# A change to a kernel

A Trainium2 kernel in raw Bass. Each change is traced through the code before it is run; then its result is given, and at the end why.

## The inputs

From the reference program:

~~~python
kernel_name = 'mk_seq_preln_d1_jaxref_r4_15a2a5'
~~~

The reference program's inputs, by name, type and shape:

~~~text
L0_attn_hidden_states: float32 [4, 1024, 512]
L0_attn_Wq: float32 [512, 2048]
L0_attn_Wk: float32 [512, 2048]
L0_attn_Wv: float32 [512, 2048]
L0_attn_conv_q: float32 [2048, 4]
L0_attn_conv_k: float32 [2048, 4]
L0_attn_conv_v: float32 [2048, 4]
L0_attn_Wf1: float32 [512, 128]
L0_attn_Wf2: float32 [128, 128]
L0_attn_Wb: float32 [512, 16]
L0_attn_A_log: float32 [16]
L0_attn_dt_bias: float32 [128]
L0_attn_Wg: float32 [512, 2048]
L0_attn_bg: float32 [2048]
L0_attn_norm_w: float32 [128]
L0_attn_Wo: float32 [2048, 512]
L0_ffn_gate_W: float32 [6, 512]
L0_ffn_W1: float32 [6, 512, 352]
L0_ffn_b1: float32 [6, 352]
L0_ffn_W2: float32 [6, 352, 512]
L0_ffn_b2: float32 [6, 512]
~~~

## The kernel

This version passes the check below. Parts that the changes do not touch are left out, as marked.

~~~python
from contextlib import ExitStack
import concourse.bass as bass
from concourse import mybir
P = 128
F32 = mybir.dt.float32
F32R = mybir.dt.float32r
I32 = mybir.dt.int32
U32 = mybir.dt.uint32
ALU = mybir.AluOpType
ACT = mybir.ActivationFunctionType
AX_X = mybir.AxisListType.X
class Step:
    def __init__(self, par_a=None, a=None, ja=None, a_first=False, par_m=None, m=None, jm=None, m_first=False,
                 par_b=None, b=None, h=None, j=None, ends=False, odd=None):
        self.odd = odd
        self.par_a, self.a, self.ja, self.a_first = par_a, a, ja, a_first
        self.par_m, self.m, self.jm, self.m_first = par_m, m, jm, m_first
        self.par_b, self.b, self.h, self.j, self.ends = par_b, b, h, j, ends
class Signal:
    def __init__(self, sem, per):
        self.sem, self.per = sem, per
    def at(self, unit, k):
        return unit * self.per + k
def wait_apart(eng, sem, value, passed):
    eng.wait_ge(sem, value)
    eng.sem_inc(passed, 1)
def preln_delta_moe(nc, x, Wq, Wk, Wv, conv_q, conv_k, conv_v, Wf1, Wf2, Wb, A_log, dt_bias, Wg, bg,
                    norm_w, Wo, gate_W, W1, b1, W2, b2, out):
    B, T, D = x.shape
    H = A_log.shape[0]
    HC = Wq.shape[1]
    NG = Wf2.shape[1] // H
    GG = P // NG
    KC = D // P
    J = T // P
    UC = B * P
    TAPS = conv_q.shape[1]
    HALO = TAPS - 1
    LEVELS = 7
    SCALE = float(P) ** -0.5
    L2_EPS, LN_EPS = 1e-6, 1e-5
    E, _, FF = W1.shape
    FCH = [(0, 128), (128, 128), (256, FF - 256)]
    NF = len(FCH)
    assert HC == H * P and UC == 512 and H * NG == P and H % 2 == 0 and J % 2 == 0 and J > 2 and 256 < FF <= 384
    GRAIN = 2.0 ** 46
    assert 1 << LEVELS == P
    PRODUCTS = [(2 * UC - (2 * UC >> l), UC >> l) for l in range(LEVELS + 1)]
    PC = PRODUCTS[-1][0] + PRODUCTS[-1][1]
    y_scratch = nc.dram_tensor("y_scratch", [J, B, P, H, P], F32, kind="Internal").ap()
    beta_scratch = nc.dram_tensor("beta_scratch", [H, J, UC], F32, kind="Internal").ap()
    decay_scratch = nc.dram_tensor("decay_scratch", [H, NG, J, PC], F32, kind="Internal").ap()
    with ExitStack() as whole:
        bank = [whole.enter_context(nc.psum_tensor(f"bank{i}", [P, 512], F32)) for i in range(8)]
        ident = whole.enter_context(nc.sbuf_tensor("ident", [P, P], F32))
        ones = whole.enter_context(nc.sbuf_tensor("ones", [P, P], F32))
        ln_eps = whole.enter_context(nc.sbuf_tensor("ln_eps", [P, 1], F32))
# ... lines 58 to 61 left out
def attention(nc, ctx, env):
# ... lines 63 to 65 left out
    (B, T, D, H, NG, GG, KC, J, UC, TAPS, HALO, LEVELS, SCALE, L2_EPS, LN_EPS, GRAIN, PRODUCTS, PC) = (env[n] for n in (
        "B", "T", "D", "H", "NG", "GG", "KC", "J", "UC", "TAPS", "HALO", "LEVELS", "SCALE", "L2_EPS", "LN_EPS", "GRAIN",
        "PRODUCTS", "PC"))
    y_scratch, beta_scratch, decay_scratch = env["y_scratch"], env["beta_scratch"], env["decay_scratch"]
    bank, ident, ones, ln_eps = env["bank"], env["ident"], env["ones"], env["ln_eps"]
    def sb(name, shape, dt=F32):
        return ctx.enter_context(nc.sbuf_tensor(name, shape, dt))
    def sem(name):
        return ctx.enter_context(nc.semaphore(name))
    def signal(name, per):
        return Signal(sem(name), per)
# ... lines 77 to 85 left out
    ZI = sb("ZI", [P, LEVELS - 1, UC], F32R)
    norm_w_col = sb("norm_w_col", [P, 1])
    l2_eps = sb("l2_eps", [P, 1])
    with ExitStack() as c0:
        def sb0(name, shape, dt=F32):
            return c0.enter_context(nc.sbuf_tensor(name, shape, dt))
        def sem0(name):
            return c0.enter_context(nc.semaphore(name))
# ... lines 94 to 138 left out
        NCONST = 5 + NG
        ATANH = [2.0 / n for n in range(1, 16, 2)]
        SP_STEPS = 4 + len(ATANH)
# ... lines 142 to 155 left out
            def store(j):
                sp.wait_ge(beta_steps, j * 2 + 2)
                sp.dma_start(beta_scratch[:, bass.ds(j, 1), :].rearrange("h a c -> h (a c)"),
                             b_out[:]).then_inc(scratch_stored, 16)
                sp.wait_ge(products_ready, j * LEVELS + LEVELS)
                sp.dma_start(decay_scratch.rearrange("h g j c -> (h g) j c")[:, bass.ds(j, 1), :]
                             .rearrange("h a c -> h (a c)"), decay[:]).then_inc(scratch_stored, 16)
# ... lines 163 to 241 left out
                def chained(k, ins):
                    ins.then_inc(sp_vec_steps, 1)
                    dve.wait_ge(sp_vec_steps, n + k)
# ... lines 245 to 265 left out
        def _(act):
# ... lines 267 to 271 left out
            def inverse_std(j):
                act.wait_ge(ln_steps, j * 4 + 2)
                nc.scalar.activation(log_var[:], mv[:, :, 1], ACT.Ln, bias=ln_eps[:, 0:1]).then_inc(ln_steps, 1)
                act.wait_ge(ln_steps, j * 4 + 3)
                nc.scalar.activation(rstd[:], log_var[:], ACT.Exp, scale=-0.5).then_inc(ln_steps, 1)
            def chunk(j, first):
                for k in range(KC):
                    act.wait_ge(x_transposed, j * KC + (k + 1))
                    nc.scalar.activation(xT[:, k, bass.ds(j * UC, UC)], bank[k][:], ACT.Copy).then_inc(xT_ready, 1)
                act.wait_ge(beta_logits_done, j + 1)
                if not first:
                    act.wait_ge(beta_steps, j * 2 - 1)
                nc.scalar.activation(b_exp[:], bank[5][0:H, :], ACT.Exp, scale=-1.0).then_inc(beta_exp_ready, 1)
                act.wait_ge(f1_done, j + 1)
                nc.scalar.activation(f1_sb[:], bank[4][:], ACT.Copy).then_inc(f1_ready, 1)
                if not first:
                    decays(j - 1)
# ... lines 289 to 292 left out
                act.wait_ge(sp_act_steps, j * 2 + 2)
                nc.scalar.activation(z_exp[:], z_abs[:], ACT.Exp, scale=-1.0).then_inc(z_exp_ready, 1)
            def decays(j):
                act.wait_ge(softplus_ready, j + 1)
                act.wait_ge(scratch_stored, j * 32 + 32)
                nc.scalar.activation(decay[:, 0:UC], softplus[:], ACT.Exp, scale=rate_col[:, 0:1]).then_inc(decay_ready, 1)
            inverse_std(0)
            chunk(0, True)
# ... lines 301 to 331 left out
    weights = [sb(f"weights{p}", [P, 4, KC, P]) for p in range(2)]
    taps = [sb(f"taps{p}", [P, 3, TAPS]) for p in range(2)]
    bg_col = [sb(f"bg_col{p}", [P, 1]) for p in range(2)]
    pre = sb("pre", [P, 3, B, HALO + P])
    conv = sb("conv", [P, 3, B, P])
    silu = sb("silu", [P, 2, UC])
    v_u = sb("v_u", [P, UC])
# ... lines 339 to 346 left out
    KQ = sb("KQ", [P, 2, UC])
    KQ_scan = sb("KQ_scan", [P, 2, UC])
    KR = sb("KR", [P, UC])
    X = sb("X", [P, UC], F32R)
# ... lines 351 to 362 left out
    HEAD_LOADS = 8
    REFINEMENTS = 2
# ... lines 365 to 373 left out
    diag_done = signal("diag_done", 1)
    level_done = signal("level_done", LEVELS)
    z_done = signal("z_done", LEVELS - 1)
    x_done = signal("x_done", LEVELS - 1)
    t_done = signal("t_done", LEVELS - 1)
    k_transposed = signal("k_transposed", 1)
    u_done = signal("u_done", 1)
    product_done = signal("product_done", REFINEMENTS)
    correction_done = signal("correction_done", REFINEMENTS)
    o_state_done = signal("o_state_done", 1)
    delta_done = signal("delta_done", 1)
    o_done = signal("o_done", 1)
    s_done = signal("s_done", 1)
    y_sums_done = signal("y_sums_done", 1)
    qk_halo_ready, v_halo_ready = signal("qk_halo_ready", 1), signal("v_halo_ready", 1)
    qk_conv_steps, v_conv_steps = signal("qk_conv_steps", 2 * TAPS), signal("v_conv_steps", TAPS)
    state_ready = signal("state_ready", 1)
    chunk_decay_ready = signal("chunk_decay_ready", 1)
    residual_ready = signal("residual_ready", REFINEMENTS)
    delta_refined = signal("delta_refined", REFINEMENTS)
    hats_ready = signal("hats_ready", 1)
    unit_ready = signal("unit_ready", 1)
    scaled = signal("scaled", LEVELS)
    pairs_ready = signal("pairs_ready", LEVELS + 1)
    t1_ready = signal("t1_ready", 1)
    x1_ready = signal("x1_ready", 1)
    zi_ready = signal("zi_ready", LEVELS - 1)
    yg_ready = signal("yg_ready", 1)
    y_ready = signal("y_ready", 1)
    qk_pre_ready, v_pre_ready = signal("qk_pre_ready", 2), signal("v_pre_ready", 1)
    scan_ready = signal("scan_ready", 1)
    pairs_kept = signal("pairs_kept", 1)
    silu_ready = signal("silu_ready", 2)
    squares_ready = signal("squares_ready", 2)
    v_silu_ready = signal("v_silu_ready", 1)
    sums_taken = signal("sums_taken", 2)
    rnorm_ready = signal("rnorm_ready", 2)
# ... lines 411 to 420 left out
    square_ready = signal("square_ready", 2)
    squares_rest_ready = signal("squares_rest_ready", 2)
    keys_scaled = signal("keys_scaled", LEVELS)
    def wait(eng, sig, unit, k):
        eng.wait_ge(sig.sem, sig.at(unit, k))
    def cols(b):
        return slice(b * P, (b + 1) * P)
    def half_cols(b):
        return slice(b * (P // 2), (b + 1) * (P // 2))
    def halves(ap, l, which):
        if len(ap.shape) == 2:
            return ap.rearrange("p (m two s) -> p m two s", two=2, s=1 << l)[:, :, which, :]
        return ap.rearrange("p k (m two s) -> p k m two s", two=2, s=1 << l)[:, :, :, which, :]
    def products(odd, l):
        at, n = PRODUCTS[l]
        return decay_u[odd][:, at:at + n]
    def by_batch(ap):
        return ap.rearrange("p (b t) -> p b t", b=B)
    def on_each_batch(ap):
        return ap.unsqueeze(1).to_broadcast([P, B, P])
    def walk(eng, step):
        step(Step(par_a=0, a=0, ja=0, a_first=True, odd=0))
        step(Step(par_a=0, a=1, ja=1, par_m=0, m=0, jm=0, m_first=True, odd=1))
        def head(h, par, last):
            with eng.Fori(0, J // 2 - 1) as jj:
                for odd in range(2):
                    j = eng.snap(jj * 2 + odd)
                    b = eng.snap(h * J + j)
                    step(Step(par_a=par, a=b + 2, ja=j + 2, par_m=par, m=b + 1, jm=j + 1, par_b=par, b=b, h=h, j=j, odd=odd))
            b = h * J + (J - 2) if isinstance(h, int) else eng.snap(h * J + (J - 2))
            if last:
                step(Step(par_m=par, m=b + 1, jm=J - 1, par_b=par, b=b, h=h, j=J - 2, odd=0))
                step(Step(par_b=par, b=b + 1, h=h, j=J - 1, ends=True, odd=1))
            else:
                step(Step(par_a=1 - par, a=b + 2, ja=0, a_first=True, par_m=par, m=b + 1, jm=J - 1, par_b=par, b=b, h=h,
                          j=J - 2, odd=0))
                b = b + 1 if isinstance(h, int) else eng.snap(h * J + (J - 1))
                step(Step(par_a=1 - par, a=b + 2, ja=1, par_m=1 - par, m=b + 1, jm=0, m_first=True, par_b=par, b=b, h=h,
                          j=J - 1, ends=True, odd=1))
        with eng.Fori(0, H // 2 - 1) as hp:
            for par in range(2):
                head(hp * 2 + par, par, False)
        head(H - 2, 0, False)
        head(H - 1, 1, True)
    block = ctx.enter_context(nc.Block())
    @block.sync
    def _(sp):
        def load_head(h, par):
            at = bass.ds(h * P, P)
            for m, W in enumerate((Wq, Wk, Wv, Wg)):
                sp.dma_start(weights[par][:, m, :, :], W.rearrange("(k p) n -> p k n", p=P)[:, :, at]) \
                    .then_inc(head_loaded, 16)
            for m, c in enumerate((conv_q, conv_k, conv_v)):
                sp.dma_start(taps[par][:, m, :], c[at, :]).then_inc(head_loaded, 16)
            sp.dma_start(bg_col[par][:], bg.rearrange("(c o) -> c o", o=1)[at, :]).then_inc(head_loaded, 16)
        def load_unit(h, j, odd):
            sp.dma_start(beta_u[:], beta_scratch[bass.ds(h, 1), bass.ds(j, 1), :].rearrange("a b c -> (a b) c")
                         .to_broadcast([P, UC])).then_inc(unit_loaded.sem, 16)
            rows = decay_scratch[bass.ds(h, 1), :, bass.ds(j, 1), :].rearrange("a g b c -> (a g) (b c)")
            sp.dma_start(decay_u[odd][:], rows.unsqueeze(1).to_broadcast([NG, GG, PC])).then_inc(unit_loaded.sem, 16)
        load_head(0, 0)
        load_unit(0, 0, 0)
        def buffers_free(u, first):
            wait_apart(sp, unit_ready.sem, unit_ready.at(u, 1), sp_waits_passed)
            if not first:
                wait_apart(sp, keys_scaled.sem, keys_scaled.at(u - 1, LEVELS), sp_waits_passed)
                wait_apart(sp, chunk_decay_ready.sem, chunk_decay_ready.at(u - 1, 1), sp_waits_passed)
        def head(h, par, last):
            first = isinstance(h, int) and h == 0
            start = 0
# ... lines 491 to 495 left out
                start = 1
            if start < J // 2 - 1:
                with sp.Fori(start, J // 2 - 1) as jj:
                    for odd in range(2):
                        j = sp.snap(jj * 2 + odd)
                        buffers_free(sp.snap(h * J + j), False)
                        load_unit(h, sp.snap(j + 1), 1 - odd)
            at = h * J if isinstance(h, int) else sp.snap(h * J)
            buffers_free(at + J - 2, False)
            load_unit(h, J - 1, 1)
            if not last:
                buffers_free(at + J - 1, False)
                load_unit(h + 1, 0, 0)
        def load_next(h, par):
            wait(sp, gate_ready, h * J - 1, 1)
            wait(sp, v_conv_steps, h * J - 1, TAPS)
            load_head(h + 1, 1 - par)
        sp.wait_ge(head_loaded, 16 * HEAD_LOADS)
        load_head(1, 1)
        head(0, 0, False)
        with sp.Fori(0, H // 2 - 1) as hp:
            load_next(hp * 2 + 1, 1)
            head(hp * 2 + 1, 1, False)
            load_next(hp * 2 + 2, 0)
            head(hp * 2 + 2, 0, False)
        head(H - 1, 1, True)
    @block.tensor
    def _(pe):
        def step(s):
            a, m, b = s.a, s.m, s.b
            def project(w, ks):
                u, par, j, done = (a, s.par_a, s.ja, qk_projected) if w < 2 else \
                    (m, s.par_m, s.jm, (v_projected, gate_projected)[w - 2])
                if u is None:
                    return
                if ks[0] == 0:
                    if w == 0 and s.a_first:
                        pe.wait_ge(head_loaded, a * (16 * HEAD_LOADS // J) + 16 * HEAD_LOADS)
                    if w < 2:
                        if b is not None:
                            wait(pe, v_pre_ready if w == 0 else gate_ready, b, 1)
                        elif m is not None:
                            wait(pe, qk_pre_ready, m, w + 1)
                    elif a is not None:
                        wait(pe, qk_pre_ready, a, w - 1)
                    elif w == 2:
                        wait(pe, v_pre_ready, b, 1)
                    else:
                        wait(pe, gate_ready, b, 1)
                for k in ks:
                    last = nc.tensor.matmul(bank[w % 2][:], weights[par][:, w, k, :], xT[:, k, bass.ds(j * UC, UC)],
                                            start=k == 0, stop=k == KC - 1)
                if ks[-1] == KC - 1:
                    last.then_inc(done.sem, 1)
            def diagonal():
                if m is None:
                    return
                wait(pe, unit_ready, m, 1)
                if b is not None:
                    wait(pe, k_rows_ready, b, 1)
                for i in range(B):
                    last = nc.tensor.matmul(bank[4][:, cols(i)], KR[:, cols(i)], q_hat[:, cols(i)], start=True, stop=True)
                last.then_inc(diag_done.sem, 1)
            def level(l):
                if m is None:
                    return
                if l == 0:
                    wait(pe, unit_ready, m, 1)
                else:
                    wait(pe, scaled, m, l)
                    wait(pe, keys_scaled, m, l)
# ... lines 567 to 572 left out
            def transpose_pairs():
                if m is None:
                    return
                wait(pe, pairs_ready, m, LEVELS + 1)
                pe.wait_ge(state_ready.sem, m + 1)
                for i in range(B):
                    last = nc.tensor.matmul(bank[7][:, cols(i)], pairs[:, 0, cols(i)], ident_r[:], start=True, stop=True)
                last.then_inc(t_done.sem, 1)
            def inverse_z(l):
                if b is None:
                    return
                if l == 1:
                    wait(pe, t1_ready, b, 1)
                else:
                    wait(pe, t_ready, b, l - 1)
                for i in range(B):
                    last = nc.tensor.matmul(bank[5][:, half_cols(i)], pairs[:, l, cols(i)], halves(T_inv[:, cols(i)], l, 0),
                                            start=True, stop=True)
                last.then_inc(z_done.sem, 1)
            def inverse_xt(l):
# ... lines 593 to 607 left out
                last.then_inc(x_done.sem, 1)
            def sums(which):
                if a is None:
                    return
                wait(pe, squares_rest_ready, a, which + 1)
                if which == 1:
                    wait(pe, sums_taken, a, 1)
# ... lines 615 to 621 left out
            def apply_inverse(to):
                for i in range(B):
                    last = nc.tensor.matmul(bank[5][:, cols(i)], X[:, cols(i)], to[:, cols(i)], start=True, stop=True)
                return last
# ... lines 626 to 638 left out
            def correct_by_residual(n):
                if b is None:
                    return
                wait(pe, residual_ready, b, n + 1)
                apply_inverse(residual).then_inc(correction_done.sem, 1)
# ... lines 644 to 670 left out
            if b is not None:
                wait(pe, v_silu_ready, b, 1)
                wait(pe, scan_ready, b, 1)
                for i in range(B):
# ... lines 675 to 721 left out
    @block.vector
    def _(dve):
        dve.sem_inc(state_ready.sem, 1)
        def step(s):
            a, m, b = s.a, s.m, s.b
            def halo(u, first, before, steps, per, rows, ready):
                if u is None:
                    return
                if before is not None:
                    wait(dve, steps, before, per)
                if first:
                    nc.vector.memset(pre[:, rows, :, 0:HALO], 0.0).then_inc(ready.sem, 1)
                else:
                    nc.vector.tensor_copy(pre[:, rows, :, 0:HALO], pre[:, rows, :, P:P + HALO]).then_inc(ready.sem, 1)
            def convolve(w, which=range(TAPS)):
                u, before, par = (a, m, s.par_a) if w < 2 else (m, b, s.par_m)
                if u is None:
                    return
                steps, n = (qk_conv_steps, w * TAPS) if w < 2 else (v_conv_steps, 0)
                if 0 in which:
                    if w < 2:
                        wait(dve, qk_pre_ready, u, w + 1)
                    else:
                        wait(dve, v_pre_ready, u, 1)
                    if before is not None:
                        if w < 2:
                            wait(dve, squares_rest_ready, before, w + 1)
                        else:
                            wait(dve, v_silu_ready, before, 1)
                    nc.vector.tensor_scalar(conv[:, w], pre[:, w, :, 0:P], taps[par][:, w, 0:1], None,
                                            ALU.mult).then_inc(steps.sem, 1)
                for t in which:
                    if t == 0:
                        continue
                    wait(dve, steps, u, n + t)
                    nc.vector.scalar_tensor_tensor(conv[:, w], pre[:, w, :, t:t + P], taps[par][:, w, t:t + 1], conv[:, w],
                                                   ALU.mult, ALU.add).then_inc(steps.sem, 1)
            def scale(l):
                if m is None:
                    return
                wait(dve, level_done, m, l + 1)
                if l == 0:
                    wait(dve, unit_ready, m, 1)
                else:
                    wait(dve, scaled, m, l)
                blocks = UC >> (l + 1)
                pair = products(1 - s.odd, l).rearrange("p (m two) -> p m two", two=2)
                second_halves = halves(KQ[:], l, 1)
                nc.vector.tensor_tensor(second_halves, second_halves,
                                        pair[:, :, 0:1].unsqueeze(1).to_broadcast([P, 2, blocks, 1 << l]),
                                        ALU.mult).then_inc(scaled.sem, 1)
            def keep_diagonal():
                if m is None:
                    return
                wait_apart(dve, diag_done.sem, diag_done.at(m, 1), dve_waits_passed)
                if b is not None:
                    wait_apart(dve, pairs_kept.sem, pairs_kept.at(b, 1), dve_waits_passed)
                nc.vector.copy_predicated(by_batch(all_pairs[:, 1]), on_each_batch(ident[:].bitcast(I32)),
                                          by_batch(bank[4][:])).then_inc(pairs_ready.sem, 1)
            def keep_pairs(l):
# ... lines 782 to 788 left out
                if b is not None:
                    if l == 0:
                        wait(dve, x1_ready, b, 1)
                        wait(dve, t1_ready, b, 1)
                    else:
                        wait(dve, z_done, b, l)
                nc.vector.scalar_tensor_tensor(halves(pairs[:, l], l, 1), src[:, 0], 1.0 / GRAIN, mask, ALU.mult,
                                               ALU.mult).then_inc(pairs_ready.sem, 1)
            def first_inverse():
                if m is None:
                    return
                wait(dve, t_done, m, 1)
                nc.vector.tensor_tensor(T_inv[:], bank[7][:], ident_each[:], ALU.add).then_inc(t1_ready.sem, 1)
            def add_identity_to_z(l):
                if b is None:
                    return
                wait(dve, z_done, b, l)
                nc.vector.tensor_tensor(halves(ZI[:, l - 1], l, 0),
                                        bank[5][:, 0:UC // 2].rearrange("p (m s) -> p m s", s=1 << l),
                                        halves(ident_each[:], l, 0), ALU.add).then_inc(zi_ready.sem, 1)
            def take_residual(n):
                if b is None:
                    return
                wait(dve, product_done, b, n + 1)
                if n == 0:
                    wait(dve, u_kept, b, 1)
                nc.vector.tensor_tensor(residual[:], bank[7][:], U_sb[:], ALU.add).then_inc(residual_ready.sem, 1)
            def correct_delta(n):
                if b is None:
                    return
                wait(dve, correction_done, b, n + 1)
                if n >= 1:
                    wait(dve, delta_refined, b, n)
                nc.vector.tensor_tensor(delta[:], delta[:], bank[5][:], ALU.add).then_inc(delta_refined.sem, 1)
            def unit_inputs():
                if a is None:
                    return
                wait(dve, rnorm_ready, a, 2)
                wait(dve, unit_loaded, a, 32)
                nc.vector.tensor_tensor(k_hat[:], silu[:, 1], rnorm[:, 1], ALU.mult)
                nc.vector.scalar_tensor_tensor(q_hat[:], silu[:, 0], SCALE, rnorm[:, 0], ALU.mult,
                                               ALU.mult).then_inc(hats_ready.sem, 1)
                wait(dve, hats_ready, a, 1)
                if m is not None:
                    wait(dve, k_transposed, m, 1)
                nc.vector.tensor_tensor(KR[:], k_hat[:], beta_u[:], ALU.mult)
                if m is not None:
                    wait(dve, scan_ready, m, 1)
                decay = products(s.odd, 0)
                nc.vector.scalar_tensor_tensor(KQ[:, 0], k_hat[:], -1.0, decay, ALU.mult, ALU.mult)
                nc.vector.tensor_tensor(KQ[:, 1], q_hat[:], decay, ALU.mult).then_inc(unit_ready.sem, 1)
            halo(a, s.a_first, m, qk_conv_steps, 2 * TAPS, slice(0, 2), qk_halo_ready)
            halo(m, s.m_first, b, v_conv_steps, TAPS, slice(2, 3), v_halo_ready)
            add_identity_to_z(1)
            keep_diagonal()
            scale(0)
            keep_pairs(0)
            for l in range(1, LEVELS - 1):
                add_identity_to_z(l + 1)
                scale(l)
                keep_pairs(l)
                if l >= 2:
                    convolve(l // 2 - 1, range(l % 2 * 2, l % 2 * 2 + 2))
            convolve(2, range(2))
            take_residual(0)
            scale(LEVELS - 1)
            correct_delta(0)
            keep_pairs(LEVELS - 1)
            take_residual(1)
            correct_delta(1)
            convolve(2, range(2, TAPS))
            if b is not None:
                wait(dve, o_done, b, 1)
# ... lines 862 to 864 left out
                if s.ends:
                    nc.vector.memset(state[:], 0.0).then_inc(state_ready.sem, 1)
                else:
                    wait(dve, chunk_decay_ready, b, 1)
                    for i in range(B):
# ... lines 870 to 886 left out
    def _(act):
        act.sem_inc(y_stored, 16)
        act.sem_inc(y_sums_free, 1)
        def step(s):
            a, m, b = s.a, s.m, s.b
            def take_projection(w):
                u = a if w < 2 else m
                if u is None:
                    return
                projected, halo_ready, ready, n = (qk_projected, qk_halo_ready, qk_pre_ready, w + 1) if w < 2 else \
                    (v_projected, v_halo_ready, v_pre_ready, 1)
                wait(act, projected, u, n)
                if w != 1:
                    wait(act, halo_ready, u, 1)
                nc.scalar.activation(pre[:, w, :, HALO:HALO + P], by_batch(bank[w % 2][:]),
                                     ACT.Copy).then_inc(ready.sem, 1)
            def silu_squares(w):
                if a is None:
                    return
                wait(act, qk_conv_steps, a, (w + 1) * TAPS)
                if w == 0 and m is not None:
                    wait(act, unit_ready, m, 1)
                nc.scalar.activation(silu[:, w], conv[:, w].rearrange("p b t -> p (b t)"),
                                     ACT.Silu).then_inc(silu_ready.sem, 1)
                wait(act, silu_ready, a, w + 1)
                nc.scalar.activation(squares[:, w], silu[:, w], ACT.Square).then_inc(squares_ready.sem, 1)
            def silu_v():
                if b is None:
                    return
                wait(act, v_conv_steps, b, TAPS)
                nc.scalar.activation(v_u[:], conv[:, 2].rearrange("p b t -> p (b t)"),
                                     ACT.Silu).then_inc(v_silu_ready.sem, 1)
            def silu_gate():
                if b is None:
                    return
                wait(act, gate_projected, b, 1)
                nc.scalar.activation(gate[:], bank[1][:], ACT.Silu, bias=bg_col[s.par_b][:, 0:1]).then_inc(gate_ready.sem, 1)
            def inverse_norm(w):
                if a is None:
                    return
                wait(act, sums_done, a, w + 1)
                if w == 0 and m is not None:
                    wait(act, unit_ready, m, 1)
                nc.scalar.activation(rnorm[:, w], bank[2][:], ACT.Ln, bias=l2_eps[:, 0:1]).then_inc(sums_taken.sem, 1)
                wait(act, sums_taken, a, w + 1)
                nc.scalar.activation(rnorm[:, w], rnorm[:, w], ACT.Exp, scale=-0.5).then_inc(rnorm_ready.sem, 1)
            def take_t(l):
                if b is None:
                    return
                wait(act, t_done, b, l + 1)
                nc.scalar.activation(halves(T_inv[:], l, 0), bank[7][:, 0:UC // 2].rearrange("p (m s) -> p m s", s=1 << l),
                                     ACT.Copy).then_inc(t_ready.sem, 1)
            def take_x(l):
                if b is None:
                    return
                wait(act, x_done, b, l)
                nc.scalar.activation(halves(X[:], l, 1), bank[6][:, 0:UC // 2].rearrange("p (m s) -> p m s", s=1 << l),
                                     ACT.Copy).then_inc(x_ready.sem, 1)
            silu_gate()
            take_projection(0)
            take_t(1)
            take_x(1)
            silu_v()
            take_t(2)
            take_x(2)
            take_projection(1)
            take_t(3)
            take_x(3)
            take_t(4)
            take_x(4)
            silu_squares(0)
            take_t(5)
            take_x(5)
            if b is not None:
                wait(act, u_done, b, 1)
                nc.scalar.activation(U_r[:], bank[7][:], ACT.Copy).then_inc(u_ready.sem, 1)
                nc.scalar.activation(U_sb[:], bank[7][:], ACT.Copy).then_inc(u_kept.sem, 1)
            take_x(6)
            take_projection(2)
            if b is not None:
                wait(act, delta_done, b, 1)
                nc.scalar.activation(delta[:], bank[5][:], ACT.Copy).then_inc(delta_ready.sem, 1)
            silu_squares(1)
            nc.scalar.preload_act_table_set("natural_log_exp_and_others")
            inverse_norm(0)
            inverse_norm(1)
            if m is not None:
                wait(act, scaled, m, LEVELS)
                if b is not None:
                    wait(act, o_state_done, b, 1)
                nc.scalar.activation(KQ_scan[:], KQ[:], ACT.Copy).then_inc(scan_ready.sem, 1)
            if b is not None:
                wait(act, yg_ready, b, 1)
                nc.scalar.activation(y_sq[:], yg[:], ACT.Square).then_inc(y_sq_ready.sem, 1)
            if m is not None:
                wait(act, k_transposed, m, 1)
                if b is not None:
                    wait(act, s_done, b, 1)
                nc.scalar.activation(k_rows[:], bank[4][:], ACT.Copy).then_inc(k_rows_ready.sem, 1)
                wait(act, pairs_ready, m, LEVELS + 1)
                if b is not None:
                    wait(act, o_done, b, 1)
                nc.scalar.activation(pairs_scan[:], all_pairs[:], ACT.Copy).then_inc(pairs_kept.sem, 1)
            if b is not None:
                wait(act, y_sums_done, b, 1)
                nc.scalar.activation(y_rn[:], bank[2][:], ACT.Ln, bias=ln_eps[:, 0:1]).then_inc(y_sums_free, 1)
                act.wait_ge(y_sums_free, b + 2)
                nc.scalar.activation(y_rn[:], y_rn[:], ACT.Exp, scale=-0.5).then_inc(y_rn_ready.sem, 1)
                wait(act, y_ready, b, 1)
                act.dma_start(y_scratch[bass.ds(s.j, 1), :, :, bass.ds(s.h, 1), :].rearrange("a b v h t -> v (a b h) t"),
# ... lines 997 to 1000 left out
    def _(pool):
        def scale_keys(u, odd, l):
            if l == 0:
                wait_apart(pool, unit_ready.sem, unit_ready.at(u, 1), pool_waits_passed)
            else:
                wait_apart(pool, scaled.sem, scaled.at(u, l), pool_waits_passed)
                wait_apart(pool, keys_scaled.sem, keys_scaled.at(u, l), pool_waits_passed)
            wait_apart(pool, level_done.sem, level_done.at(u, l + 1), pool_waits_passed)
            first_halves = halves(KR[:], l, 0)
            second = products(odd, l).rearrange("p (m two) -> p m two", two=2)[:, :, 1:2]
            nc.gpsimd.tensor_tensor(first_halves, first_halves, second.to_broadcast([P, UC >> (l + 1), 1 << l]),
                                    ALU.mult).then_inc(keys_scaled.sem, 1)
        def squares_left(u, w):
            if u is None:
                return
            wait_apart(pool, silu_ready.sem, silu_ready.at(u, w + 1), pool_waits_passed)
            nc.gpsimd.tensor_tensor(conv[:, w].rearrange("p b t -> p (b t)"), silu[:, w], silu[:, w],
                                    ALU.mult).then_inc(square_ready.sem, 1)
            wait_apart(pool, square_ready.sem, square_ready.at(u, w + 1), pool_waits_passed)
            wait_apart(pool, squares_ready.sem, squares_ready.at(u, w + 1), pool_waits_passed)
            nc.gpsimd.tensor_tensor(squares_rest[:, w], conv[:, w].rearrange("p b t -> p (b t)"), squares[:, w],
                                    ALU.subtract).then_inc(squares_rest_ready.sem, 1)
        def step(s):
            if s.m is None:
                squares_left(s.a, 0)
                squares_left(s.a, 1)
                return
            for l in range(LEVELS):
                if l >= LEVELS - 2:
                    squares_left(s.a, l - (LEVELS - 2))
                scale_keys(s.m, 1 - s.odd, l)
            wait_apart(pool, t_done.sem, t_done.at(s.m, 1), pool_waits_passed)
            nc.gpsimd.tensor_tensor(X[:], pairs[:, 0], ident_each[:], ALU.add).then_inc(x1_ready.sem, 1)
        walk(pool, step)
def mixture(nc, ctx, env):
    (x, Wo, gate_W, W1, b1, W2, b2, out, y_scratch, bank, ident, ones, ln_eps) = (env[n] for n in (
        "x", "Wo", "gate_W", "W1", "b1", "W2", "b2", "out", "y_scratch", "bank", "ident", "ones", "ln_eps"))
    (B, T, D, H, KC, J, E, FF, FCH, NF, LN_EPS) = (env[n] for n in (
        "B", "T", "D", "H", "KC", "J", "E", "FF", "FCH", "NF", "LN_EPS"))
    TOP = 2
    HALVES = T // 512
    GROUPS = HALVES * TOP * NF
    LAST = FCH[-1][1]
    BIAS_ROW = LAST
    assert LAST < P and LAST % 32 == 0
    QUARTERS = 4
    HQ = H // QUARTERS
    SUM_AT, LOGITS_AT, EXPS_AT, SPREAD_AT = 0, min(1, J - 2), min(2, J - 2), J - 2
    def sb(name, shape, dt=F32):
        return ctx.enter_context(nc.sbuf_tensor(name, shape, dt))
    def sem(name):
        return ctx.enter_context(nc.semaphore(name))
# ... lines 1053 to 1110 left out
    EXPERT_LOADS = 16 * TOP * 3
    FIRST_LOADS = 16 * 3
    ROUTE_STEPS = 7
# ... lines 1114 to 1116 left out
        def load_tile(b, j):
            n = b * J + j
            if n >= 2:
                sp.wait_ge(x1_ready, n - 1)
            sp.dma_start(y_in[j % 2][:], y_scratch[j, b].rearrange("v h t -> v h t")).then_inc(tile_loaded[j % 2], 16)
            sp.dma_start(x_in[j % 2][:], x[b, j * P:(j + 1) * P, :]).then_inc(tile_loaded[j % 2], 16)
# ... lines 1123 to 1157 left out
    def _(pe):
        def transpose_tile(b, j):
            n = b * J + j
            pe.wait_ge(xn_ready, n + 1)
            if n >= 2:
                pe.wait_ge(xnT_ready, n - 1)
            for k in range(KC):
                last = nc.tensor.transpose(bank[2 + j % 2][:, k * P:(k + 1) * P], xn[j % 2][:, k * P:(k + 1) * P], ident[:])
            last.then_inc(xn_transposed, 1)
        def attend_tile(b, j):
            n = b * J + j
            pe.wait_ge(tile_loaded[j % 2], 32 * (n // 2 + 1))
            if n >= 2:
                pe.wait_ge(x1_ready, n - 1)
            for h in range(H):
                if n == 0 and h % HQ == 0:
                    pe.wait_ge(wo_loaded[h // HQ], 16)
                last = nc.tensor.matmul(bank[j % 2][:], y_in[j % 2][:, h, :], wo[:, h, :], start=h == 0, stop=h == H - 1)
            last.then_inc(attn_done, 1)
        def gate_logits(b):
            if b == 0:
                pe.wait_ge(gate_loaded, 16 * KC)
            pe.wait_ge(token_sum_ready, b + 1)
            if b >= 1:
                pe.wait_ge(o_ready, min(b, B - 2) * J)
            for k in range(KC):
                last = nc.tensor.matmul(bank[6][0:1, 0:E], token_sum[:, k:k + 1], gate_w[:, k, :], start=k == 0, stop=k == KC - 1)
            last.then_inc(logits_done, 1)
        def spread_share(b):
            pe.wait_ge(share_ready, b + 1)
            nc.tensor.matmul(bank[7][:, 0:TOP], ones[0:1, :], share[:], start=True, stop=True).then_inc(share_spread, 1)
        def widen(b, t, n, c):
            g = (t * TOP + n) * NF + c
            f0, fn = FCH[c]
            if t == 0 and c == 0:
                pe.wait_ge(first_loaded[n], b * FIRST_LOADS + FIRST_LOADS)
            if b * GROUPS + g >= 2:
                pe.wait_ge(h_ready, b * GROUPS + g - 1)
            for k in range(KC):
                last = nc.tensor.matmul(bank[4 + g % 2][0:fn, :], w1[:, n, k, f0:f0 + fn],
                                        xnT[b % 2][:, k, t * 512:(t + 1) * 512], start=k == 0, stop=k == KC - 1)
            last.then_inc(h_done, 1)
        def narrow(b, j):
            if b * J + j >= 2:
                pe.wait_ge(o_ready, b * J + j - 1)
            for n in range(TOP):
                for c, (f0, fn) in enumerate(FCH):
                    rows = fn + 1 if c == NF - 1 else fn
                    last = nc.tensor.matmul(bank[6 + j % 2][:], hT[0:rows, n, c, j * P:(j + 1) * P], w2_share[0:rows, n, c],
                                            start=n == 0 and c == 0, stop=n == TOP - 1 and c == NF - 1)
            last.then_inc(ffn_done, 1)
        def experts(b, then):
# ... lines 1210 to 1220 left out
            pe.wait_ge(h_ready, b * GROUPS + GROUPS)
            pe.wait_ge(spread_ready, (b if then is None else then) + 1)
            for j in range(J):
                narrow(b, j)
# ... lines 1225 to 1255 left out
        def sum_tokens(b):
            dve.wait_ge(xnT_ready, b * J + J)
            nc.vector.tensor_reduce(token_sum[:], xnT[b % 2][:], AX_X, ALU.add).then_inc(token_sum_ready, 1)
        def chained(b, k, ins):
            ins.then_inc(route_steps, 1)
            dve.wait_ge(route_steps, b * ROUTE_STEPS + k)
        def choose(b):
            dve.wait_ge(logits_done, b + 1)
            chained(b, 1, nc.vector.tensor_scalar(logits[:, 0:E], bank[6][0:1, 0:E], 1.0 / T, None, ALU.mult))
            chained(b, 2, nc.vector.max(top_val[:], logits[:]))
            nc.vector.max_index(top_idx[:], top_val[:], logits[:]).then_inc(choice_ready, 1)
            chained(b, 3, nc.vector.tensor_scalar(neg_max[:], top_val[:, 0:1], -1.0, None, ALU.mult))
        def weigh(b):
            dve.wait_ge(exps_ready, b * 2 + 2)
            chained(b, 4, nc.vector.reciprocal(inv_sum[:], exp_sum[:]))
            chained(b, 5, nc.vector.tensor_scalar(top_prob[:], top_exp[:], inv_sum[:], None, ALU.mult))
            chained(b, 6, nc.vector.tensor_tensor(prob_sum[:], top_prob[:, 0:1], top_prob[:, 1:2], ALU.add))
            chained(b, 7, nc.vector.reciprocal(inv_prob[:], prob_sum[:]))
            nc.vector.tensor_scalar(share[:], top_prob[:], inv_prob[:], None, ALU.mult).then_inc(share_ready, 1)
        def take_spread(b):
            dve.wait_ge(share_spread, b + 1)
            nc.vector.tensor_copy(share_all[:], bank[7][:, 0:TOP]).then_inc(spread_ready, 1)
        def scale_experts(b):
            dve.wait_ge(experts_loaded, b * EXPERT_LOADS + EXPERT_LOADS)
            dve.wait_ge(spread_ready, b + 1)
            if b >= 1:
                dve.wait_ge(ffn_done, b * J)
            for n in range(TOP):
                nc.vector.tensor_scalar(w2_share[:, n, 0:2], w2[:, n, 0:2], share_all[:, n:n + 1], None, ALU.mult)
                last = nc.vector.tensor_scalar(w2_share[0:LAST + 1, n, 2], w2[0:LAST + 1, n, 2], share_all[0:LAST + 1, n:n + 1],
                                               None, ALU.mult)
            last.then_inc(w2_ready, 1)
        def finish_tile(b, j):
            n = b * J + j
            dve.wait_ge(ffn_done, n + 1)
            if n >= 2:
                dve.wait_ge(out_stored[j % 2], 16 * (n // 2))
            nc.vector.tensor_tensor(o_out[j % 2][:], bank[6 + j % 2][:], x1[b % 2][:, j], ALU.add).then_inc(o_ready, 1)
# ... lines 1294 to 1321 left out
    def _(act):
        def normalise_tile(b, j):
            n = b * J + j
            act.wait_ge(ln_steps, 4 * n + 2)
            nc.scalar.activation(log_var[:], mv[:, 1:2], ACT.Ln, bias=ln_eps[:, 0:1]).then_inc(ln_steps, 1)
            act.wait_ge(ln_steps, 4 * n + 3)
            nc.scalar.activation(rstd[:], log_var[:], ACT.Exp, scale=-0.5).then_inc(ln_steps, 1)
        def take_transposed(b, j):
            act.wait_ge(xn_transposed, b * J + j + 1)
            nc.scalar.activation(xnT[b % 2][:, :, j * P:(j + 1) * P], bank[2 + j % 2][:].rearrange("p (k t) -> p k t", k=KC),
                                 ACT.Copy).then_inc(xnT_ready, 1)
        def exponents(b):
            act.wait_ge(route_steps, b * ROUTE_STEPS + 3)
            nc.scalar.activation(exps[:], logits[:, 0:E], ACT.Exp, bias=neg_max[:], accum_out=exp_sum[:]).then_inc(exps_ready, 1)
            nc.scalar.activation(top_exp[:], top_val[:, 0:TOP], ACT.Exp, bias=neg_max[:]).then_inc(exps_ready, 1)
        def gelus(b, then):
            g = 0
            for t in range(HALVES):
                for n in range(TOP):
                    for c, (f0, fn) in enumerate(FCH):
                        act.wait_ge(h_done, b * GROUPS + (g + 1))
                        nc.scalar.activation(hT[0:fn, n, c, t * 512:(t + 1) * 512], bank[4 + g % 2][0:fn, :], ACT.Gelu,
                                             bias=b1_col[0:fn, n, c:c + 1]).then_inc(h_ready, 1)
                        if then is not None and g == min(4, GROUPS - 3):
                            exponents(then)
                        g += 1
        def store_tiles(b):
            for j in range(J):
                act.wait_ge(o_ready, b * J + (j + 1))
                act.dma_start(out[b, j * P:(j + 1) * P, :], o_out[j % 2][:]).then_inc(out_stored[j % 2], 16)
# ... lines 1352 to 1371 left out
_INS = ["hidden_states", "Wq", "Wk", "Wv", "conv_q", "conv_k", "conv_v", "Wf1", "Wf2", "Wb", "A_log", "dt_bias", "Wg",
        "bg", "norm_w", "Wo"]
_INS = ["L0_attn_" + n for n in _INS] + ["L0_ffn_" + n for n in ("gate_W", "W1", "b1", "W2", "b2")]
def kernel(**inputs):
# ... lines 1376 to 1381 left out
    for name in _INS:
        a = _np.ascontiguousarray(inputs[name])
        arrays[f"in_{name}"] = a
        args.append(nc.dram_tensor(f"in_{name}", a.shape, _mybir.dt.from_np(a.dtype), kind="ExternalInput").ap())
    shape = inputs["L0_attn_hidden_states"].shape
    args.append(nc.dram_tensor("out_0", shape, _mybir.dt.from_np(_np.dtype("float32")), kind="ExternalOutput").ap())
# ... lines 1388 to 1391 left out
~~~

## The check

Each version is built for the chip and then run in the instruction-level simulator with its race detector on. The run must end, and the outputs must be finite and agree with the reference within bounds. A version can fail by a data race, a semaphore race, a deadlock, NaN or inf, wrong values, a read of memory that it has not written, or a refusal by the build. The simulator fills memory that was never written with NaN and refuses most reads of bytes that still belong to an earlier tile. The race detector takes semaphore waits and drains, with what follows from them, as order. Queue order serves between TensorE's matmuls and transposes, except in the row-tile case below; on another engine it does not order a compute instruction's write after an earlier compute instruction's read, whatever the distance. It also counts as data races, when nothing orders them, two engines on one PSUM bank and 32-partition quadrant, reads included; two matmuls from different row tiles of one tiling mode into one bank and quadrant; and two Pool instructions in which different Q7 cores both read or both write the same 16 partitions, the cores being counted from each operand's start partition. A wait on an engine's compute instruction covers its earlier compute instructions. Most reads of SBUF or PSUM bytes last written under another tensor's name are refused, padding included.

## Change 1, to the kernel above

~~~diff
--- before.py
+++ after.py
@@ -734,22 +734,10 @@
                 else:
                     nc.vector.tensor_copy(pre[:, rows, :, 0:HALO], pre[:, rows, :, P:P + HALO]).then_inc(ready.sem, 1)
             def convolve(w, which=range(TAPS)):
-                u, before, par = (a, m, s.par_a) if w < 2 else (m, b, s.par_m)
+                u, par = (a, s.par_a) if w < 2 else (m, s.par_m)
                 if u is None:
                     return
                 steps, n = (qk_conv_steps, w * TAPS) if w < 2 else (v_conv_steps, 0)
-                if 0 in which:
-                    if w < 2:
-                        wait(dve, qk_pre_ready, u, w + 1)
-                    else:
-                        wait(dve, v_pre_ready, u, 1)
-                    if before is not None:
-                        if w < 2:
-                            wait(dve, squares_rest_ready, before, w + 1)
-                        else:
-                            wait(dve, v_silu_ready, before, 1)
-                    nc.vector.tensor_scalar(conv[:, w], pre[:, w, :, 0:P], taps[par][:, w, 0:1], None,
-                                            ALU.mult).then_inc(steps.sem, 1)
                 for t in which:
                     if t == 0:
                         continue
@@ -900,6 +888,21 @@
                     wait(act, halo_ready, u, 1)
                 nc.scalar.activation(pre[:, w, :, HALO:HALO + P], by_batch(bank[w % 2][:]),
                                      ACT.Copy).then_inc(ready.sem, 1)
+            def first_tap(w):
+                u, before, par = (a, m, s.par_a) if w < 2 else (m, b, s.par_m)
+                if u is None:
+                    return
+                ready, n, steps = (qk_pre_ready, w + 1, qk_conv_steps) if w < 2 else (v_pre_ready, 1, v_conv_steps)
+                wait(act, ready, u, n)
+                if w == 1:
+                    wait(act, qk_halo_ready, u, 1)
+                if before is not None:
+                    if w < 2:
+                        wait(act, squares_rest_ready, before, w + 1)
+                    else:
+                        wait(act, v_silu_ready, before, 1)
+                nc.scalar.activation(conv[:, w], pre[:, w, :, 0:P], ACT.Copy,
+                                     scale=taps[par][:, w, 0:1]).then_inc(steps.sem, 1)
             def silu_squares(w):
                 if a is None:
                     return
@@ -946,12 +949,14 @@
             take_projection(0)
             take_t(1)
             take_x(1)
+            first_tap(0)
             silu_v()
             take_t(2)
             take_x(2)
             take_projection(1)
             take_t(3)
             take_x(3)
+            first_tap(1)
             take_t(4)
             take_x(4)
             silu_squares(0)
@@ -966,6 +971,7 @@
             if b is not None:
                 wait(act, delta_done, b, 1)
                 nc.scalar.activation(delta[:], bank[5][:], ACT.Copy).then_inc(delta_ready.sem, 1)
+            first_tap(2)
             silu_squares(1)
             nc.scalar.preload_act_table_set("natural_log_exp_and_others")
             inverse_norm(0)
~~~

### Trace

**Step 1. The hunks.**
- Hunk 1, DVE `convolve`: drops tap 0, meaning `tensor_scalar` into `conv[:, w]`. Its waits on `qk_pre_ready`/`v_pre_ready` and `squares_rest_ready`/`v_silu_ready` go with it, as does its increment of `qk_conv_steps`/`v_conv_steps`.
- Hunk 2, ACT: a new `first_tap(w)` reads `pre[:, w, :, 0:P]` and `taps[par][:, w, 0:1]`, writes `conv[:, w]`, and increments the same semaphores.
- Hunk 3: `first_tap(0)` after `take_x(1)`, and `first_tap(1)` after `take_x(3)`.
- Hunk 4: `first_tap(2)` after the `delta` copy and before `silu_squares(1)`.

**Step 2. Counts.** The split `range(l % 2 * 2, l % 2 * 2 + 2)` at l = 2..5 covers taps 0..3, so TAPS is 4. `qk_conv_steps` has 8 per unit. Now 2 come from ACT and 6 from DVE, so the total is still 8. `v_conv_steps` has 4: 1 from ACT and 3 from DVE. The totals agree with `halo`, `load_next` and `silu_v`.

**Step 3. Operand legality.** ACT takes a `[P, 1]` pointer scale; the Trainium skill (ScalarE: Activation LUTs) describes `func(scale * in + bias)` with per-partition pointer operands. `rstd` and `decay` already use `scale=`, the latter with `rate_col[:, 0:1]`. Input and output are both [P, B, P] fp32 in SBUF. The value is `pre * tap0`, the same product as before.

**Step 4. Is `pre` ready for the ACT read?** `first_tap(0)` waits `qk_pre_ready` 2u+1, which follows `take_projection(0)`; that one waited for the halo. `first_tap(1)` waits 2u+2 and the halo. `first_tap(2)` waits `v_pre_ready`, whose producer waited `v_halo_ready`. For later overwrites, the DVE halo of unit u+1 waits `qk_conv_steps` at 8(u+1), the full total, so both ACT taps are covered. Projections overwrite `pre` on ACT after that halo. This closes.

**Step 5. Is `taps[par]` loaded and kept?** PE waits `head_loaded` before the first projection of a head, and ACT waits `qk_projected`, so the load is ordered before the read. A refill waits `gate_ready` and `v_conv_steps` at `h * J - 1` with TAPS. That is a full v unit, including the ACT tap at its start. Earlier q/k taps on ACT precede it in the chain.

**Step 6. Is the old content of `conv` finished with?** Pool's square writes `conv[:, w]` and its subtraction reads it, ending in `squares_rest_ready`. `first_tap` waits for that at `before`, w+1. For w = 2 the reader is `silu_v` on ACT, and `v_silu_ready` is waited on. The removed DVE waits matter for later taps, but tap 1 waits for the ACT increment, which follows them.

**Step 7. Can the new position of `first_tap(2)` block?** DVE `convolve(2, range(2))` waits `v_conv_steps` 4m+1. ACT reaches it after `delta_done` for b. The next DVE line in the passing order, `take_residual(0)`, needs `product_done`. The PE residual-product body is in a left-out part, so its exact waits are not visible. Among the inputs ACT needs earlier are `take_x(6)` and zi level 6, and `add_identity_to_z(6)` is issued at l = 5, before this convolve. `keep_diagonal` and the scales up to 5 are also earlier. No cycle appears in the printed lines. With b None, only `take_projection(2)` precedes it.

**Step 8. Can `first_tap(0)` and `first_tap(1)` block?** DVE at l = 2 needs `first_tap(0)`, behind `take_x(1)`; zi level 1 was issued at the start of the step. DVE at l = 4 needs `first_tap(1)`, behind `take_x(3)`; zi level 3 is issued at l = 2 before that level's convolve. Both progress.

**Step 9. Does `qk_conv_steps` still name one instruction per value?** Take the first step, a = 0, m and b None. ACT runs `take_projection(0)`, `first_tap(0)`, `take_projection(1)`, `first_tap(1)`, `silu_squares(0)`. The first five incrementing instructions are:
- ACT `first_tap(0)`: 0 to 1.
- DVE w=0, t=1: waits 1, then increments.
- DVE w=0, t=2: `wait(dve, steps, u, n + t)`, that is ≥ 2.
- DVE w=0, t=3: waits ≥ 3.
- ACT `first_tap(1)`: increments whenever its waits pass.

The waits of `first_tap(1)` are `qk_pre_ready` 2 and `qk_halo_ready` 1. Neither depends on DVE taps of w = 0: `qk_pre_ready` comes from ACT copies after PE projections, and the halo memset precedes all taps. So value 2 can come from DVE tap 1 or from `first_tap(1)`. The wait for ≥ 2 can then pass with tap 1 unfinished.

**Step 10. Does anything else order `first_tap(1)` behind the three DVE taps?** In step 0, `take_t` and `take_x` return at once because b is None. In a middle step, `take_x(3)` needs zi level 3, issued on DVE before `convolve(0, range(0, 2))`, so it implies no w = 0 tap either. `squares_rest_ready` concerns unit m, the earlier one. Nothing closes it. In the old code DVE alone incremented this semaphore in a chained order; now two engines do so unordered.

**Step 11. Consequences of the same fault.** `silu_squares(0)` waits ≥ 8a+4. `first_tap(0)`, `first_tap(1)` and DVE taps 1 and 2 make 4 while tap 3 is still writing `conv[:, 0]`. ACT may then read it unfinished. DVE tap 2 reading tap 1's output has the same hole, and the Trainium skill (VectorE: DVE Perf Modes) says the DRAIN does not make a same-engine read-after-write safe. These are data races following from the ambiguous count.

**Step 12. Does `v_conv_steps` share this?** It has one ACT tap per unit, then DVE taps 1..3 wait 1, 2, 3. The next unit's ACT tap waits `v_silu_ready`, which followed count 4. This one stays a chain.

**Step 13. Weighing.** The count fault exists in the very first step on every schedule, since `first_tap(1)`'s increment is unordered with the DVE waits for 2 and 3. The semaphore ambiguity is the root. The data race on `conv` is the nearest alternative report. Forecast: the check stops with a semaphore race on `qk_conv_steps`.

Verdict before the run: it fails with a semaphore race (chance of passing: 3 in 100).

### Result

The version failed with a semaphore race.

~~~text
SemaphoreRace: Activation (I-9703) increments semaphore 149:qk_conv_steps from 4 to 5 and is not ordered after DVE (I-6390)'s wait for it >= 2, which can be met by DVE (I-6388) (incremented it to 2) and also by this update: on hardware the wait may pass after either.
~~~

## Trying a fix

Step 9 found it: the Activation's 4-to-5 increment on `qk_conv_steps` is `first_tap(1)`, unordered with DVE's wait for 2. A repair must hold that increment until all four w = 0 taps are counted; the wait in `silu_squares(0)` already does this, so the call belongs behind it.

~~~diff
--- before.py
+++ after.py
@@ -957,8 +957,8 @@
             take_t(3)
             take_x(3)
-            first_tap(1)
             take_t(4)
             take_x(4)
             silu_squares(0)
+            first_tap(1)
             take_t(5)
             take_x(5)
~~~

ACT waits for 8a + 4 before `first_tap(1)` raises the count to 8a + 5, so every value has one producer again and totals stay 8. DVE now meets that tap at l = 4 behind ACT's `take_x(4)`; this needs zi level 4, issued at l = 3, and no printed line closes a cycle. The left-out PE order, and the late `first_tap(2)` behind the `delta` copy, remain the risks of a deadlock. Chance of passing: 86 in 100.

The patched version passed the check.

The pass confirms that every count of `qk_conv_steps` is ordered, and that the moved call and the unmoved `first_tap(2)` do not deadlock; the patched version was not run on a chip. The patch cures the fault. It gives up the overlap of `first_tap(1)` with the w = 0 taps and its place ahead of `take_t(4)`. "A repair must hold that increment" is too strong: a semaphore of its own would also do.

## Why change 1 failed

For a wait for at least a count, an increment that it did not count and that could stand in for one that it counted must be ordered after the wait or after the increments that it counted. The first half of this comes from the message. Before the change, DVE alone incremented the semaphore, and each tap after tap 0 waited for the one before.

A chip would be exposed too, as step 11 sets out for tap 2 and `silu_squares(0)`. Actual corruption: not run.

The trace in hindsight. The forecast was right. Step 9 decided it, and step 10 looked for an ordering line and found none. One sentence of step 7 is false: with b None, `take_projection(2)` is not all that precedes `first_tap(2)` on ACT. In the second step `take_projection(0)`, `first_tap(0)`, `take_projection(1)`, `first_tap(1)` and `silu_squares(0)` also run before it. Their DVE inputs are issued before `convolve(2, range(2))`, so the forecast does not change. Step 7 rested on left-out product and delta lines, and step 10's middle-step claim partly on the left-out `inverse_xt`. The patched version keeps `first_tap(0)` and `first_tap(2)` in their places and passes, which settles the doubt about a deadlock at those two for the simulator. The pass speaks for the later place of `first_tap(1)` only. The data races of step 11 share the mixed count. In the patched version `silu_squares(0)` waits for 4 before ACT issues `first_tap(1)`, so that 4 can only mean the four w = 0 taps.

To carry over. When one step of a counted chain moves to another engine, check for each wait on the shared semaphore that every increment it does not count is ordered after that wait or after the increments that it counts. Matching totals per unit do not show that each value names one instruction.
